# A change to a kernel

A Trainium2 kernel in raw Bass for eight cores. Each change is traced through the code before it is run; then its result is given, and at the end why.

## The kernel

This version passes the check below. Parts that the changes do not touch are left out, as marked.

~~~python
from contextlib import ExitStack
import concourse.bass as bass
from concourse import mybir
F32 = mybir.dt.float32
F32R = mybir.dt.float32r
I32 = mybir.dt.int32
BF16 = mybir.dt.bfloat16
ALU = mybir.AluOpType
ACT = mybir.ActivationFunctionType
AX = mybir.AxisListType.X
LN_EXP = "natural_log_exp_and_others"
NCORES = 8
P = 128
BALL, S, D = 16, 256, 128
B = BALL // NCORES
U = S // P
NT = B * U
TOK = NT * P
K = 64
EPS = 1e-5
class Scope:
    def __init__(self, nc, stack, prefix, sems):
        self.nc, self.stack, self.prefix, self.sems = nc, stack, prefix, sems
    def sb(self, name, shape, dt=F32):
        return self.stack.enter_context(self.nc.sbuf_tensor(f"{self.prefix}_{name}", shape, dt))
    def ps(self, name, shape, dt=F32):
        return self.stack.enter_context(self.nc.psum_tensor(f"{self.prefix}_{name}", shape, dt))
    def sem(self, name):
        self.sems.append(self.nc.alloc_semaphore(f"{self.prefix}_{name}"))
        return self.sems[-1]
def bcast(ap, n, where):
    return ap.unsqueeze(where).to_broadcast(list(ap.shape[:where]) + [n] + list(ap.shape[where:]))
def product(pe, out, lhsT, rhs):
    for n, (a, b) in enumerate(((0, 1), (1, 0), (0, 0))):
        mm = pe.matmul(out, lhsT(a), rhs(b), start=(n == 0), stop=(n == 2))
    return mm
def keep_busy(pe, out, operand, n):
    for _ in range(n):
        pe.matmul(out, operand, operand, start=True, stop=True)
# ... lines 40 to 46 left out
class Norm:
    def __init__(self, m, name, n, sems):
        self.n, self.sems = n, sems
# ... lines 50 to 53 left out
        self.base = sems.n_counted
# ... lines 55 to 59 left out
    def finish(self, dve):
        dve.wait_ge(self.sems.counted, self.base + self.n)
        for t in range(self.n):
            dve.bn_aggr(self.mv[:, t, :], self.stats[:, t, :]).then_inc(self.sems.counted, 1)
# ... lines 64 to 74 left out
class Weights:
# ... lines 76 to 85 left out
    def wait(self, eng, group):
        eng.wait_ge(self.loaded[group], 16 * len(self.groups[group]))
class CounterBuffers:
    PACK, BITS = 3, 7
    GROUPS = -(-K // PACK)
    BATCH = GROUPS // 2
# ... lines 92 to 103 left out
def row_counter(b, m, w, bias):
    NEVER = -1e30
    PACK, BITS, GROUPS, BATCH = b.PACK, b.BITS, b.GROUPS, b.BATCH
# ... lines 107 to 145 left out
    def unpack(dve):
        base = 11 + 2 * (BATCH + 1)
# ... lines 148 to 167 left out
class ExpertHalves:
    def __init__(self, keep, w):
        self.raw = [w["ge_wg"], w["ge_wu"]]
        _, self.experts, f = w.dram["ge_wg"].shape
# ... lines 172 to 174 left out
        self.xnT = keep.sb("rows_normed_T", [D, TOK])
# ... lines 176 to 194 left out
    def normalise(self, dve, norm, x, u):
        norm.ready(dve)
        for b in range(B):
            norm.tile(dve, self.xn[:, B * u + b, :], x[:, B * u + b, :], b).then_inc(self.xn_ready, 1)
    def turn(self, pe, ident, bank, u):
        pe.wait_ge(self.xn_ready, B * u + B)
        for b in range(B):
            mm = pe.transpose(bank[:, P * b : P * b + P], self.xn[:, B * u + b, :], ident[:, :])
        mm.then_inc(self.xn_turned, 1)
    def copy_turned(self, act, bank, u):
        some = slice(B * P * u, B * P * u + B * P)
# ... lines 206 to 208 left out
    def split(self, dve, u):
        some = slice(B * P * u, B * P * u + B * P)
# ... lines 211 to 213 left out
    def copy_high(self, act, i):
        n, some = self.parts[i]
        act.activation(self.halves[n][:, 0, some, :], self.raw[n][:, some, :], ACT.Copy).then_inc(self.high, 1)
    def subtract(self, dve, i):
        n, some = self.parts[i]
        dve.wait_ge(self.high, i + 1)
        dve.tensor_tensor(self.halves[n][:, 1, some, :], self.raw[n][:, some, :], self.halves[n][:, 0, some, :], ALU.subtract).then_inc(self.low, 1)
class CrossContext:
    H, HD = 16, 64
    HP = H // 2
# ... lines 224 to 227 left out
        self.valued = keep.sb("valued", [P, B, self.HP, D])
        self.mask_halves = keep.sb("mask_halves", [P, 2, NT, K], F32R)
        self.ident = keep.sb("ident_rounded", [P, P], F32R)
    def begin(self, m, banks):
        self.blocks = {n: m.sb(f"{n}_blocks", [P, B, self.HP, 2, K]) for n in ("key", "value")}
        self.banks = banks
# ... lines 234 to 244 left out
        pool.tensor_copy(self.ident[:, :], self.w["ident"][:, :]).then_inc(self.mask_low, 1)
    def project(self, pe, which):
# ... lines 247 to 250 left out
        weight = self.w["xa_wk" if which == "key" else "xa_wv"]
# ... lines 252 to 256 left out
    def copy_blocks(self, act, which, half):
        act.wait_ge(self.project_mm, (2 if which == "value" else 0) + half + 1)
        for e in range(2):
            src = self.banks[half].rearrange("p (c b k) -> p c b k", c=4, b=B)
            act.activation(self.blocks[which][:, :, 4 * half : 4 * half + 4, e, :].rearrange("p b c k -> p c b k"), src,
                           ACT.Identity, scale=self.w["ga_pmask"][:, e : e + 1]).then_inc(self.block_ready, 1)
    def fold(self, pe, j):
# ... lines 264 to 267 left out
        bank = self.banks[j % 2]
# ... lines 269 to 279 left out
    def copy_folded(self, act, j):
        act.wait_ge(self.fold_mm, j + 1)
        bank = self.banks[j % 2]
# ... lines 283 to 289 left out
class SelfBuffers:
    H, HD = 16, 64
    HP, Q = H // 2, B * H
    PP = P // BALL
    NALL = S // PP
    HT = NALL // U
    def __init__(self, nc, sems):
        H, HP, Q, HT, NALL = self.H, self.HP, self.Q, self.HT, self.NALL
# ... lines 298 to 313 left out
            self.xnT = m.sb("xnT", [D, 2, NT * P], F32R)
# ... lines 315 to 320 left out
            self.probsT = m.sb("probsT", [P, U, HT, 2 * Q])
            self.xall = m.sb("x_all", [P, NALL, D])
            self.qk = m.sb("queries", [D, S // 2, B, H, 2])
class GatheredKeys:
    H, HD = 16, 8
    HP, VW = H // 2, 2 * (HD + 1)
# ... lines 327 to 331 left out
def attentions(nc, block, stack, x, ident, w, sems, own_norm, all_norm, ga_norms, next_norms, bias, sa, gathered, halves, cross):
    H, HD, HP, Q, PP, NALL, HT = sa.H, sa.HD, sa.HP, sa.Q, sa.PP, sa.NALL, sa.HT
# ... lines 334 to 338 left out
    xall, xallT, xnT, ah, mh, qk, yT = sa.xall, sa.xallT, sa.xnT, sa.ah, sa.mh, sa.qk, sa.yT
    wqT, wkT, one, idle, ccol, qbias = sa.wqT, sa.wkT, sa.one, sa.idle, sa.ccol, sa.qbias
    spread, probsT, shifted, probs = sa.spread, sa.probsT, sa.shifted, sa.probs
# ... lines 342 to 344 left out
    IN = HT // 2
    banks = m.ps("banks", [P, 8, 512])
# ... lines 347 to 351 left out
    scored, soft, exp_ready, probsT_ready = (m.sem(n) for n in ("scored", "soft", "exp_ready", "probsT_ready"))
    attended, o_copied, projected, x_out = (m.sem(n) for n in ("attended", "o_copied", "projected", "x_out"))
# ... lines 354 to 380 left out
    GH, GD, GP, VW = gathered.H, gathered.HD, gathered.HP, gathered.VW
# ... lines 382 to 386 left out
    glogits = g.sb("logits", [P, GH, K])
# ... lines 388 to 390 left out
    gprobsT = g.sb("probsT", [P, 2, GP, P])
# ... lines 392 to 394 left out
    ps_s = banks[:, 4:6, :].rearrange("p n (h k) -> p (n h) k", k=K)
# ... lines 396 to 405 left out
    gscored, logits_ready, max_ready, shifted_ready = (g.sem(n) for n in ("scored", "logits_ready", "max_ready", "shifted_ready"))
    gexp_ready, probs_turned, gprobsT_ready = (g.sem(n) for n in ("exp_ready", "probs_turned", "probsT_ready"))
    gattended, rinv_ready, o_ready = g.sem("attended"), g.sem("rinv_ready"), g.sem("o_ready")
# ... lines 409 to 443 left out
    def _(pe):
# ... lines 445 to 454 left out
        def fold_queries(half):
            pe.wait_ge(qk_loaded[half], 32)
            for i in range(4):
                for n in (2 * half, 2 * half + 1):
                    h = heads[4 * n + i]
                    r, c = HD * (h % 2), h // 2
                    bank, at = place(h)
# ... lines 462 to 469 left out
        def turn(j):
            n, last = 4 * j // CT, (4 * j + 3) % CT
            pe.wait_ge(xn_ready, OWN_TILES * n + min(OWN_TILES, last + 1))
            if last >= OWN_TILES:
                pe.wait_ge(xn_pool, (CT - OWN_TILES) * n + last + 1 - OWN_TILES)
            if j >= 2:
                pe.wait_ge(xallT_ready, j - 1)
            else:
                pe.wait_ge(qbias_ready, 1)
            for i in range(4):
                mm = pe.transpose(psum_bank[x_bank[j % 2]][:, P * i : P * i + P], xall[:, 4 * j + i, :], ident[:, :])
            mm.then_inc(xn_turned, 1)
# ... lines 482 to 514 left out
        def scores(u, some):
# ... lines 516 to 562 left out
        def attend(u, half, some):
            for i in some:
                if i == 0 and half == 0:
                    pe.wait_ge(probsT_ready, u + 1)
                    if u:
                        pe.wait_ge(o_copied, 7)
                        pe.wait_ge(key_ready, 1)
                        pe.wait_ge(val_ready, 1)
                    else:
                        pe.wait_ge(m_ready, 4)
                if i == 0 and half == 1:
                    pe.wait_ge(o_copied, 8 * u + 1)
                for k in range(4):
                    rows, i_u = slice(2 * BALL * k, 2 * BALL * k + 2 * BALL), IN * half + i
                    mm = pe.matmul(psum_bank[o_banks[u][half][k]][:, 2 * Q * i : 2 * Q * i + 2 * Q], xall[rows, HT * u + i_u, :],
                                   probsT[rows, u, i_u, :], start=True, stop=True)
            if i == IN - 1:
                mm.then_inc(attended, 1)
# ... lines 581 to 626 left out
        def turn_probs(n, half):
            if half == 0:
                pe.wait_ge(gexp_ready, n + 1)
            if n:
                pe.wait_ge(gprobsT_ready, 2 * n + half - 1)
            elif half:
                pe.wait_ge(x_out, NT)
            for c in range(4 * half, 4 * half + 4):
                mm = pe.transpose(ps_p[:, c, :], gprobs[:, n % 2, P * c : P * c + P], ident[:, :])
            mm.then_inc(probs_turned, 1)
# ... lines 637 to 776 left out
        def copy_o(u, half, some=range(4)):
# ... lines 778 to 844 left out
        for half in range(2):
# ... lines 846 to 867 left out
    def _(dve):
# ... lines 869 to 901 left out
        def softmax(u):
            dve.wait_ge(scored, u + 1)
            logits = psum_bank[s_bank[u]].rearrange("p (g t) -> p g t", t=BALL)
# ... lines 905 to 924 left out
        def add(u):
            dve.wait_ge(y_turned, u + 1)
            some = slice(B * u, B * u + B)
# ... lines 928 to 937 left out
        def take_values():
            dve.wait_ge(val_mm, 1)
            dst = vals[:, :, :, :].rearrange("p b c (e w) -> p (b c) e w", e=2)[:, :, :, 0:GD]
            src = ps_v.rearrange("p b (c e d) -> p (b c) e d", e=2, d=GD)
# ... lines 942 to 963 left out
        def gather_add(u):
            dve.wait_ge(gprojected, u + 1)
            some = slice(B * u, B * u + B)
# ... lines 967 to 1004 left out
def gated_experts(nc, block, stack, x, ident, w, sems, norms, next_norms, halves, rows, done):
    E, F, TOP = 8, 256, 2
# ... lines 1007 to 1013 left out
    xnT, xT = halves.xnT, halves.xT
    gt = m.sb("gate", [P, 16, NT, E])
    gs = m.sb("gate_stats", [P, 14, NT])
    weight = m.sb("weight", [P, NT, E])
# ... lines 1018 to 1020 left out
    ps_y = [m.ps(f"ps_y{n}", [P, NT, D]) for n in range(3)]
    ps_l = m.ps("ps_l", [P, 512])
    logits_mm = m.sem("logits_mm")
    gated, gate_root, gate_exp = m.sem("gated"), m.sem("gate_root"), m.sem("gate_exp")
# ... lines 1025 to 1092 left out
    def _(dve):
# ... lines 1094 to 1114 left out
        def choose(n, step):
# ... lines 1116 to 1125 left out
            dve.tensor_tensor(pick, mark, bcast(first, E, 2), ALU.is_equal).then_inc(gated, 1)
# ... lines 1127 to 1130 left out
        def weigh():
# ... lines 1132 to 1135 left out
            dve.tensor_reduce(gs[:, 9, :], g(13), AX, ALU.add).then_inc(gated, 1)
            dve.wait_ge(gated, 24)
            dve.tensor_scalar(gs[:, 10, :], gs[:, 9, :], EPS, None, ALU.add).then_inc(gated, 1)
            dve.wait_ge(gated, 25)
            dve.reciprocal(gs[:, 11, :], gs[:, 10, :]).then_inc(gated, 1)
            dve.wait_ge(gated, 26)
            dve.tensor_tensor(weight[:, :, :], g(13), bcast(gs[:, 11, :], E, 2), ALU.mult).then_inc(gated, 1)
# ... lines 1143 to 1151 left out
        def add(e):
# ... lines 1153 to 1155 left out
            if e == 0:
                dve.tensor_tensor(x[:, :, :], x[:, :, :], ps_y[0][:, :, :], ALU.add).then_inc(added, 1)
            else:
                for t in range(NT):
                    op = dve.scalar_tensor_tensor(x[:, t, :], ps_y[e % 3][:, t, :], weight[:, t, e - 1 : e], x[:, t, :], ALU.mult, ALU.add)
# ... lines 1161 to 1171 left out
        for u in range(U):
            dve.wait_ge(last_mm, u + 1)
            for t in range(B * u, B * u + B):
                dve.scalar_tensor_tensor(x[:, t, :], ps_y[(NE - 1 + u) % 3][:, t, :], weight[:, t, NE - 2 : NE - 1], x[:, t, :],
                                         ALU.mult, ALU.add).then_inc(last_added, 1)
            for t in range(B * u, B * u + B):
                dve.wait_ge(last_added, t + 1)
                next_norms[u].count(dve, x[:, t, :], t % B)
            next_norms[u].finish(dve)
        for u in range(U):
            rows.normalise(dve, next_norms[u], x, range(B * u, B * u + B))
# ... lines 1183 to 1189 stand in the diff
    FAR = -120.0
    m = Scope(nc, stack, "ss", sems)
    dirs = "fb"
    m.sb("rows_kept", [P, 2, NT, D])
    xnT = rows.xnT
    rows.begin(m)
    pad = m.sb("padded", [P, DIRS, CH, B, S + TAPS - 1])
    acc = m.sb("convolved", [P, DIRS, CH, B, S])
    xs = m.sb("xs", [P, DIRS, CH, B, S])
    cs = m.sb("c_rows", [P, DIRS, NT * P])
    sz = m.sb("silu_z", [P, DIRS, NT, INNER])
    xb = m.sb("x_and_b", [P, DIRS, NT, INNER + STATE])
    sc = m.sb("scores", [P, DIRS, NT, P])
    small = m.sb("small", [P, 10, DIRS, NT, HEADS])
    aneg = m.sb("a_neg", [P, DIRS, HEADS])
    ow = m.sb("out_w", [P, DIRS, 2, D])
# ... lines 1206 to 1219 left out
    y_out = m.sb("y_out", [P, DIRS, NT, D])
    ssq = m.sb("sum_squares", [P, DIRS, NT])
    mean = m.sb("mean_square", [P, DIRS, NT])
    ln_mean = m.sb("ln_mean", [P, DIRS, NT])
    rms = m.sb("inverse_rms", [P, DIRS, NT])
    padded = m.sem("padded")
    in_mm, in_ready, z_mm, z_ready, dt_ready = (m.sem(n) for n in ("in_mm", "in_ready", "z_mm", "z_ready", "dt_ready"))
    own_tap, dt_mm = m.sem("own_tap"), m.sem("dt_mm")
    conv, xs_ready, c_mm, c_ready = (m.sem(n) for n in ("conv", "xs_ready", "c_mm", "c_ready"))
    g_mm, g_ready, turned_in, xb_ready = (m.sem(n) for n in ("g_mm", "g_ready", "turned_in", "xb_ready"))
    prep, a_sem, masked_ready, d_mm, ex_ready = (m.sem(n) for n in ("prep", "act_prep", "a_masked_ready", "d_mm", "ex_ready"))
    edge_ready, u_ready, mt_ready, ud_ready = (m.sem(n) for n in ("edge_ready", "u_ready", "mt_ready", "ud_ready"))
    state_mm, state_ready, inter_mm, inter_ready = (m.sem(n) for n in ("state_mm", "state_ready", "inter_mm", "inter_ready"))
# ... lines 1233 to 1242 stand in the diff
    inclusive = lambda d: w[f"{dirs[d]}_inclusive"]
    conv_w, conv_b = lambda d: w[f"{dirs[d]}_conv_w"], lambda d: w[f"{dirs[d]}_conv_b"]
    dt, a = small[:, 8, :, :, :], small[:, 9, :, :, :]
    def tile(v, q):
        d, b = v // B, v % B
        return d, U * b + (1 - q if d else q)
# ... lines 1249 to 1253 left out
    @block.gpsimd
    def _(pool):
        for d in range(DIRS):
            pool.memset(pad[:, d, :, :, hole(d) : hole(d) + TAPS - 1], 0.0).then_inc(padded, 1)
        w.wait(pool, "ss")
        pool.wait_ge(prep, 9)
        def mask_decays(v, q):
# ... lines 1261 to 1263 left out
            pool.tensor_tensor(an[:, q, :, :], bcast(inclusive(d)[:, :], HEADS, 1), bcast(a[:, d, g, :], P, 2), ALU.mult).then_inc(masked_ready, 1)
        def skip(v, q):
            d, g = tile(v, q)
            if v:
                pool.wait_ge(y2_ready, 2 * v + q - 1)
            pool.wait_ge(xb_ready, NT * d + g + 1)
            view = xb[:, d, g, 0:INNER].rearrange("p (h d) -> p h d", h=HEADS)
            pool.tensor_tensor(xd[:, q, :, :], view, bcast(w["ss_dp"][:, d, :], HEADDIM, 2), ALU.mult).then_inc(xd_ready, 1)
        mask_decays(0, 0)
        mask_decays(0, 1)
        for v in range(NV):
# ... lines 1275 to 1280 left out
    def _(pe):
        w.wait(pe, "ss")
        def project(d):
            win = w[f"{dirs[d]}_in"]
            for c in range(CH):
# ... lines 1286 to 1288 left out
                pe.matmul(ps_in[c][:, :], win[:, INNER + P * c : INNER + P * c + P], xnT[:, :], start=True, stop=True).then_inc(in_mm, 1)
# ... lines 1290 to 1344 left out
        def carry(v, q):
            d, g = tile(v, q)
            if q == 0:
                if v:
                    pe.wait_ge(inter_ready, v)
                pe.wait_ge(ud_ready, v + 1)
                pe.matmul(ps_s[0:STATE, 0:INNER], xb[:, d, g, INNER:], ud[:, :, :], start=True, stop=True).then_inc(state_mm, 1)
            else:
                pe.wait_ge(state_ready, v + 1)
                pe.matmul(ps_s[:, INNER : 2 * INNER], cs[0:STATE, d, P * g : P * g + P], st[:, :], start=True, stop=True).then_inc(inter_mm, 1)
        def turn(v, q):
            n = 2 * v + q
            pe.wait_ge(y3_ready, n + 1)
            if v:
                pe.wait_ge(out_ready, n - 1)
            for c in range(2):
                mm = pe.transpose(ps_t[q][:, P * c : P * c + P], y3[:, q, P * c : P * c + P], ident[:, :])
            mm.then_inc(turned, 1)
        def out(v, q):
            pe.wait_ge(yT_ready, 2 * v + q + 1)
            for c in range(2):
                mm = pe.matmul(ps_t[q][:, INNER : INNER + D], yT[:, q, c, :], ow[:, v // B, c, :], start=(c == 0), stop=(c == 1))
            mm.then_inc(out_mm, 1)
        pe.wait_ge(prep, 9)
        pe.wait_ge(z_ready, 2 * DIRS)
        pe.wait_ge(in_ready, DIRS * CH)
        pe.wait_ge(own_tap, DIRS * CH)
# ... lines 1372 to 1383 left out
        for v in range(NV):
# ... lines 1385 to 1390 left out
            if v:
                turn(v - 1, 1)
            if v < NV - 1:
# ... lines 1394 to 1397 left out
            if v == 0:
                pe.wait_ge(xb_ready, DIRS * NT)
                pe.wait_ge(g_ready, DIRS)
            within(v, 1)
            turn(v, 0)
            if v < NV - 1:
# ... lines 1404 to 1415 stand in the diff
        act.activation(aneg[:, :, :], w["ss_a_log"][:, :, :], ACT.Exp).then_inc(a_sem, 1)
        act.wait_ge(prep, 4)
        act.activation(small[:, 3, :, :, :], small[:, 2, :, :, :], ACT.Exp, scale=-1.0).then_inc(a_sem, 1)
        act.wait_ge(a_sem, 2)
        act.activation(small[:, 4, :, :, :], small[:, 3, :, :, :], ACT.Ln, bias=1.0).then_inc(a_sem, 1)
        act.preload_act_table(ACT.Silu)
        act.wait_ge(padded, DIRS)
        def copy_projections(d):
            for c in range(CH):
                act.wait_ge(in_mm, CH * d + c + 1)
                act.activation(pad[:, d, c, :, first(d) : first(d) + S], ps_in[c][:, :].rearrange("p (b s) -> p b s", b=B), ACT.Copy).then_inc(in_ready, 1)
                act.activation(acc[:, d, c, :, :], ps_in[c][:, :].rearrange("p (b s) -> p b s", b=B), ACT.Identity,
                               scale=conv_w(d)[:, c, TAPS - 1 : TAPS], bias=conv_b(d)[:, c : c + 1]).then_inc(own_tap, 1)
# ... lines 1429 to 1431 left out
        def features(d, c):
            act.wait_ge(conv, (TAPS - 1) * (CH * d + c + 1))
            act.activation(xs[:, d, c, :, :], acc[:, d, c, :, :], ACT.Silu).then_inc(xs_ready, 1)
        def copy_c(d):
            act.wait_ge(c_mm, d + 1)
            act.activation(cs[:, d, :], ps_c[:, :], ACT.Copy).then_inc(c_ready, 1)
        def copy_turned(d, g):
            act.wait_ge(turned_in, NT * d + g + 1)
            act.activation(xb[:, d, g, :], ps_turned[d][g % 2][:, 0 : INNER + STATE], ACT.Copy).then_inc(xb_ready, 1)
# ... lines 1441 to 1453 left out
        def decays(v, q):
# ... lines 1455 to 1458 left out
            act.activation(ex[:, q, :, :], ps_d[q][:, :].rearrange("p (h i) -> p h i", h=HEADS), ACT.Exp).then_inc(ex_ready, 1)
            if v:
                act.wait_ge(ud_ready if q == 0 else inter_ready, v)
            act.activation(eb[:, q, :], ps_e[:, 0:HEADS], ACT.Exp).then_inc(edge_ready, 1)
        def copy_state(v):
# ... lines 1464 to 1466 left out
            act.activation(st[:, :], ps_s[0:STATE, 0:INNER], ACT.Copy).then_inc(state_ready, 1)
# ... lines 1468 to 1471 left out
        def copy_gated(v, q):
# ... lines 1473 to 1476 left out
            act.activation(yT[:, q, :, :], ps_t[q][:, 0:INNER].rearrange("p (c j) -> p c j", c=2), ACT.Copy).then_inc(yT_ready, 1)
        def invert_rms(d, some, n):
            act.wait_ge(meant, n)
            act.activation(ln_mean[:, d, some], mean[:, d, some], ACT.Ln).then_inc(inv, 1)
            act.wait_ge(inv, 2 * n - 1)
            act.activation(rms[:, d, some], ln_mean[:, d, some], ACT.Exp, scale=-0.5).then_inc(inv, 1)
# ... lines 1483 to 1489 stand in the diff
            act.activation(y_out[:, d, g, :], ps_t[q][:, INNER : INNER + D], ACT.Copy).then_inc(out_ready, 1)
        decays(0, 0)
        copy_c(1)
        copy_turned(1, 0)
        copy_turned(1, 1)
        decays(0, 1)
        for v in range(NV - 1):
# ... lines 1497 to 1512 left out
        copy_state(NV - 1)
        square(NV - 2, 1)
        copy_gated(NV - 2, 1)
        invert_rms(*pair(NV - 2), NV - 1)
        square(NV - 1, 0)
        copy_out(NV - 2, 1)
        copy_gated(NV - 1, 0)
        invert_rms(*single(NV - 1, 0), NV)
# ... lines 1521 to 1528 left out
    def _(dve):
        w.wait(dve, "ss")
        def convolve(d):
            for c in range(CH):
                dve.wait_ge(in_ready, CH * d + c + 1)
                dve.wait_ge(own_tap, CH * d + c + 1)
                for n in range(TAPS - 1):
                    at = TAPS - 1 - n if d else n
                    src, dst = pad[:, d, c, :, at : at + S], acc[:, d, c, :, :]
                    if n:
                        dve.wait_ge(conv, (TAPS - 1) * (CH * d + c) + n)
                    dve.scalar_tensor_tensor(dst, src, conv_w(d)[:, c, n : n + 1], dst, ALU.mult, ALU.add).then_inc(conv, 1)
        def mask_scores(d):
            dve.wait_ge(g_mm, d + 1)
            dve.tensor_tensor(sc[:, d, :, :], ps_c[:, :].rearrange("p (g i) -> p g i", g=NT), bcast(inclusive(d)[:, :], NT, 1), ALU.mult).then_inc(g_ready, 1)
        dve.wait_ge(dt_mm, 1)
        dve.tensor_copy(small[:, 7, :, :, :].rearrange("p d g h -> p g d h"),
                        ps_dt[:, 0 : DIRS * NT * HEADS].rearrange("p (g d h) -> p g d h", d=DIRS, h=HEADS)).then_inc(dt_ready, 1)
# ... lines 1547 to 1594 left out
        def gate(v, q):
            d, g = tile(v, q)
            n = 2 * v + q
            if q == 1:
                dve.wait_ge(added, v + 1)
            else:
                dve.wait_ge(xd_ready, n + 1)
            skip = y1[:, :] if q else flat(xd[:, 0, :, :])
            dve.wait_ge(y_mm, n + 1)
            dve.tensor_tensor(y2[:, q, :], ps_y[q][:, 0:INNER], skip, ALU.add).then_inc(y2_ready, 1)
            dve.wait_ge(y2_ready, n + 1)
            if v:
                dve.wait_ge(turned, n - 1)
                dve.wait_ge(sq_ready, n - 1)
            dve.tensor_tensor(y3[:, q, :], y2[:, q, :], sz[:, d, g, :], ALU.mult).then_inc(y3_ready, 1)
# ... lines 1610 to 1637 left out
        for v in range(NV - 1):
            for q in range(2):
# ... lines 1640 to 1642 left out
                if v == 0 and q == 0:
                    mask_scores(1)
                    dve.wait_ge(g_ready, DIRS)
# ... lines 1646 to 1665 left out
class Rows:
    def __init__(self, keep):
        self.xn = keep.sb("rows", [P, NT, D])
        self.xnT = keep.sb("rows_T", [D, TOK])
# ... lines 1670 to 1672 left out
    def normalise(self, dve, norm, x, tiles):
        norm.ready(dve)
        for i, t in enumerate(tiles):
            norm.tile(dve, self.xn[:, t, :], x[:, t, :], i).then_inc(self.ready, 1)
    def turn(self, pe, ident, bank, tiles):
        self.n_ready += len(tiles)
        pe.wait_ge(self.ready, self.n_ready)
        for i, t in enumerate(tiles):
            mm = pe.transpose(bank[:, P * i : P * i + P], self.xn[:, t, :], ident[:, :])
        mm.then_inc(self.turned, 1)
    def copy(self, act, bank, columns):
        self.n_turned += 1
        act.wait_ge(self.turned, self.n_turned)
        act.activation(columns, bank[:, 0 : B * P].rearrange("p (i q) -> p i q", q=P), ACT.Copy).then_inc(self.xnT_ready, 1)
class ThresholdExperts:
    E, THRESHOLD = 8, 0.1
    G = NT // 2
    STEPS = 11
    def __init__(self, m, x, ident, w, norms, small, large):
        E = self.E
        self.x, self.ident, self.w, self.norms = x, ident, w, norms
        self.ps_t, self.ps_l = small
        self.ps_e = large
        self.xn = m.sb("te_xn", [P, NT, D])
        self.xnT = m.sb("te_xnT", [D, NT, P])
        self.gt = m.sb("te_gate", [P, 5, NT, E])
        self.gs = m.sb("te_gate_stats", [P, 6, NT])
# ... lines 1700 to 1716 stand in the diff
        pe.wait_ge(self.xn_ready, self.G * g + self.G)
        for i, t in enumerate(self.tiles(g)):
            mm = pe.transpose(self.ps_t[g][:, P * i : P * i + P], self.xn[:, t, :], self.ident[:, :])
        mm.then_inc(self.xn_turned, 1)
    def gate_logits(self, pe, g):
        self.w.wait(pe, "te")
        pe.wait_ge(self.xnT_ready, g + 1)
# ... lines 1724 to 1740 stand in the diff
        mm.then_inc(self.bias_mm, 1)
    def invert(self, act, g):
        self.norms[g].invert(act)
    def copy_turned(self, act, g):
        act.wait_ge(self.xn_turned, g + 1)
        act.activation(self.xnT[:, self.some(g), :], self.ps_t[g][:, 0 : self.G * P].rearrange("p (t q) -> p t q", q=P), ACT.Copy).then_inc(self.xnT_ready, 1)
    def exp(self, act, g):
        act.wait_ge(self.gated, self.STEPS * g + 3)
        act.activation(self.gt[:, 2, self.some(g), :], self.gt[:, 1, self.some(g), :], ACT.Exp).then_inc(self.gate_exp, 1)
# ... lines 1750 to 1811 stand in the diff
    xnT = rows.xnT[:, :].rearrange("d (t q) -> d t q", q=P)
    rowmax = m.sb("rowmax", [P, 2, H])
    shifted = m.sb("shifted", [P, 2, H, K])
    probs = m.sb("probs", [P, 2, H, K])
# ... lines 1816 to 1823 stand in the diff
    scored, max_ready, shifted_ready = (m.sem(n) for n in ("scored", "max_ready", "shifted_ready"))
    exp_ready, summed, rinv_ready, normed_ready = (m.sem(n) for n in ("exp_ready", "summed", "rinv_ready", "normed_ready"))
    probs_turned, probsT_ready, attended, x_out = (m.sem(n) for n in ("probs_turned", "probsT_ready", "attended", "x_out"))
    last_normed = m.sem("last_normed_ready")
    te = ThresholdExperts(m, x, ident, w, next_norms,
                          [(ps_s[1][:, 8 * n : 8 * n + 8, :].rearrange("p h k -> p (h k)"), ps_y[n]) for n in range(2)],
                          [ps_s[0][:, :, :].rearrange("p (e f) k -> p e (f k)", f=2), ps_a2])
    def scale(eng, n, done):
        i = n % 2
        eng.wait_ge(rinv_ready, n + 1)
        if n >= 2:
            eng.wait_ge(probs_turned, 2 * (n - 2) + 2)
        eng.tensor_tensor(normed[:, i, :].rearrange("p (h k) -> p h k", h=H), probs[:, i, :, :], bcast(rinv[:, i, :], K, 2),
                          ALU.mult).then_inc(done, 1)
    @block.gpsimd
# ... lines 1839 to 1853 stand in the diff
                               start=False, stop=True)
            mm.then_inc(scored, 1)
        def turn_probs(n):
            pe.wait_ge(*((last_normed, 1) if n == NT - 1 else (normed_ready, n + 1)))
            if n:
                pe.wait_ge(probsT_ready, 2 * n)
            for c in range(HP):
# ... lines 1861 to 1893 stand in the diff
        def exp(n):
            act.wait_ge(shifted_ready, n + 1)
            if n >= 2:
# ... lines 1897 to 1907 stand in the diff
            copy_probs(n)
            if n + 2 < NT:
                exp(n + 2)
        te.invert(act, 0)
# ... lines 1912 to 1922 stand in the diff
            i = n % 2
            dve.wait_ge(scored, n + 1)
            if n >= 2:
                dve.wait_ge(exp_ready, n - 1)
            dve.tensor_reduce(rowmax[:, i, :], ps_s[i][:, :, :], AX, ALU.max).then_inc(max_ready, 1)
            dve.wait_ge(max_ready, n + 1)
            dve.tensor_tensor(shifted[:, i, :, :], ps_s[i][:, :, :], bcast(rowmax[:, i, :], K, 2), ALU.subtract).then_inc(shifted_ready, 1)
        def invert(n):
# ... lines 1931 to 1935 left out
            dve.tensor_reduce(rowsum[:, i, :], probs[:, i, :, :], AX, ALU.add).then_inc(summed, 1)
            dve.wait_ge(summed, n + 1)
            dve.reciprocal(rinv[:, i, :], rowsum[:, i, :]).then_inc(rinv_ready, 1)
        def add(n):
            dve.wait_ge(attended, n + 1)
            dve.tensor_tensor(x[:, n, :], x[:, n, :], ps_y[n % 2][:, 0:D], ALU.add).then_inc(x_out, 1)
            dve.wait_ge(x_out, n + 1)
            next_norms[n // te.G].count(dve, x[:, n, :], n % te.G)
# ... lines 1944 to 1948 left out
        shift(3)
        invert(2)
        add(0)
        invert(3)
        scale(dve, NT - 1, last_normed)
        add(1)
# ... lines 1955 to 1971 stand in the diff
GROUPS = {
    "own": ("x", "ident"),
    "sa_bq": ("sa_bq",),
    "sa_vp": ("sa_wvT", "sa_wp", "sa_bv", "sa_bp"),
    "idx": ("idx",),
# ... lines 1977 to 1982 left out
    "te": ("te_gw", "te_gb", "te_ew", "te_eb"),
}
def decoder(nc, dram, out_dram):
    sems = []
    with ExitStack() as stack:
        m = Scope(nc, stack, "g", sems)
        w = Weights(m, dram, GROUPS)
        x, ident = w["x"], w["ident"]
        stored = m.sem("stored")
# ... lines 1992 to 1997 left out
        xa_norms = [Norm(m, f"xa{b}", U, norm_sems) for b in range(B)]
        norm = {}
        for n in ("te0", "te1"):
            norm[n] = Norm(m, n, NT // 2, norm_sems)
        def run(stage, *args):
            with ExitStack() as own, nc.Block() as block:
                stage(nc, block, own, x, ident, w, stage_sems, *args)
# ... lines 2005 to 2009 left out
        bias = m.sb("row_bias", [P, NT, K])
        sa = SelfBuffers(nc, sems)
        with ExitStack() as until_cross:
            cross = CrossContext(Scope(nc, until_cross, "xa", sems), w)
            with ExitStack() as under_experts:
                rows = Rows(Scope(nc, under_experts, "g", sems))
            with ExitStack() as until_experts:
                halves = ExpertHalves(Scope(nc, until_experts, "ge", sems), w)
                gathered = GatheredKeys(Scope(nc, until_experts, "ga", sems))
                halves.xT = Scope(nc, until_experts, "ge", sems).sb("rows_T_halves", [D, 2, TOK], F32R)
                run(attentions, own_norm, all_norm, ga_norms, ge_norms, bias, sa, gathered, halves, cross)
# ... lines 2021 to 2028 stand in the diff
    import concourse.bacc as bacc
    from concourse.bass_utils import run_bass_kernel_spmd
    c = np.ascontiguousarray
    rows = lambda v: c(np.broadcast_to(v[None], (P,) + v.shape))
    cols = lambda v: c(v.reshape(-1, P).T)
# ... lines 2034 to 2037 left out
    tiles = lambda v: c(v.reshape((B, U, P) + v.shape[2:]).transpose(2, 1, 0, 3).reshape(P, NT, v.shape[2]))
# ... lines 2039 to 2043 left out
    shared = {
# ... lines 2045 to 2051 left out
        "ga_pmask": (k[:, None] // K == np.arange(2)[None]).astype(np.float32),
# ... lines 2053 to 2057 left out
        "ge_order": rows(np.arange(8, 0, -1, dtype=np.float32)),
# ... lines 2059 to 2090 left out
~~~

## The check

Each version is built for the chip and then run in the instruction-level simulator with its race detector on. The run must end, and the outputs must be finite and agree with the reference within bounds. A version can fail by a data race, a semaphore race, a deadlock, NaN or inf, wrong values, a read of memory that it has not written, or a refusal by the build. The simulator fills memory that was never written with NaN and refuses most reads of bytes that still belong to an earlier tile.

## Change 1, to the kernel above

~~~diff
--- before.py
+++ after.py
@@ -1183,7 +1183,11 @@
 INNER, STATE, TAPS, HEADS = 256, 64, 4, 4
 HEADDIM = INNER // HEADS
 CONV = INNER + 2 * STATE
-def state_space(nc, block, stack, x, ident, w, sems, next_norms, rows):
+def put_mask(pe, cross, banks, n):
+    for half in range(2):
+        for part in range(2):
+            pe.matmul(banks[half], cross.ident[:, :], bcast(cross.mask_halves[:, part, n, :], 8, 1), start=(part == 0), stop=False)
+def state_space(nc, block, stack, x, ident, w, sems, next_norms, rows, cross, ps_scores):
     CH = CONV // P
     DIRS = 2
     NV = DIRS * B
@@ -1233,10 +1237,12 @@
     y_mm, y2_ready, y3_ready, xd_ready = (m.sem(n) for n in ("y_mm", "y2_ready", "y3_ready", "xd_ready"))
     sq_ready, turned, yT_ready, out_mm, out_ready = (m.sem(n) for n in ("sq_ready", "turned", "yT_ready", "out_mm", "out_ready"))
     meant, inv, added, summed = m.sem("meant"), m.sem("inverted"), m.sem("added"), m.sem("summed")
-    banks = [m.ps(f"ps{n}", [P, 512]) for n in range(8)]
+    banks = [ps_scores[n // 2][:, 8 * (n % 2) : 8 * (n % 2) + 8, :].rearrange("p h k -> p (h k)") for n in range(4)]
+    banks += [m.ps(f"ps{n}", [P, 512]) for n in range(4, 8)]
     ps_in, ps_z, ps_dt, ps_c = banks[0:3], banks[3:5], banks[5], banks[6]
     ps_turned = [[banks[7], banks[5]], [banks[7], banks[3]]]
     ps_d, ps_y, ps_e, ps_s, ps_t = banks[0:2], banks[2:4], banks[4], banks[5], banks[6:8]
+    turned_rows = [ps_s, ps_e]
     hole = lambda d: S if d else 0
     first = lambda d: 0 if d else TAPS - 1
     strict = lambda d: w[f"{dirs[d]}_strict"]
@@ -1404,12 +1410,17 @@
                 decays(v + 1, 1)
             out(v, 0)
         turn(NV - 1, 1)
+        pe.wait_ge(ex_ready, DIRS * NT)
+        put_mask(pe, cross, [ps_scores[0][:, 8 * half : 8 * half + 8, :] for half in range(2)], 0)
+        out(NV - 1, 1)
+        pe.wait_ge(y2_ready, DIRS * NT)
+        put_mask(pe, cross, [ps_scores[1][:, 8 * half : 8 * half + 8, :] for half in range(2)], 1)
+        pe.wait_ge(edge_ready, DIRS * NT)
         keep_busy(pe, ps_e[:, 0:P], ident[:, :], 2)
-        out(NV - 1, 1)
-        keep_busy(pe, ps_e[:, 0:P], ident[:, :], 5)
-        rows.turn(pe, ident, banks[0], [B * q for q in range(U)])
-        rows.turn(pe, ident, banks[1], [B * q + 1 for q in range(U)])
-        keep_busy(pe, ps_e[:, 0:P], ident[:, :], 4)
+        pe.wait_ge(inter_ready, NV)
+        rows.turn(pe, ident, turned_rows[0], [B * q for q in range(U)])
+        rows.turn(pe, ident, turned_rows[1], [B * q + 1 for q in range(U)])
+        keep_busy(pe, ps_t[0][:, 384:512], ident[:, :], 4)
     @block.scalar
     def _(act):
         w.wait(act, "ss")
@@ -1483,7 +1494,7 @@
         def invert_rows(b):
             next_norms[b].invert(act)
         def copy_rows(b):
-            rows.copy(act, banks[b], rows.xnT[:, :].rearrange("d (u b q) -> d b u q", b=B, u=U)[:, b, :, :])
+            rows.copy(act, turned_rows[b], rows.xnT[:, :].rearrange("d (u b q) -> d b u q", b=B, u=U)[:, b, :, :])
         def copy_out(v, q):
             d, g = tile(v, q)
             act.wait_ge(out_mm, 2 * v + q + 1)
@@ -1700,17 +1711,20 @@
         self.weight = m.sb("te_weight", [P, NT, E])
         self.wT = m.sb("te_weightT", [E, NT, P])
         self.acc = m.sb("te_acc", [P, 2, NT, D])
+        self.bias = m.sb("te_bias", [P, NT, D])
+        self.both = m.sb("te_both", [P, NT, D])
         self.xn_ready, self.xn_turned, self.xnT_ready = (m.sem(f"te_{n}") for n in ("xn_ready", "xn_turned", "xnT_ready"))
         self.logits_mm, self.gated, self.gate_exp = (m.sem(f"te_{n}") for n in ("logits_mm", "gated", "gate_exp"))
         self.turned, self.wT_ready, self.expert_mm = (m.sem(f"te_{n}") for n in ("turned", "wT_ready", "expert_mm"))
-        self.summed, self.bias_mm, self.biased, self.x_out = (m.sem(f"te_{n}") for n in ("summed", "bias_mm", "biased", "x_out"))
+        self.summed, self.bias_mm, self.bias_ready = (m.sem(f"te_{n}") for n in ("summed", "bias_mm", "bias_ready"))
+        self.both_ready, self.x_out, self.last_out = (m.sem(f"te_{n}") for n in ("both_ready", "x_out", "last_x_out"))
     def tiles(self, g):
         return range(self.G * g, self.G * g + self.G)
     def some(self, g):
         return slice(self.G * g, self.G * g + self.G)
     def store(self, sp, out_dram, stored):
         for t in range(NT):
-            sp.wait_ge(self.x_out, t + 1)
+            sp.wait_ge(*((self.last_out, 1) if t == NT - 1 else (self.x_out, t + 1)))
             sp.dma_start(out_dram[:, t, :], self.x[:, t, :]).then_inc(stored, 16)
         sp.wait_ge(stored, 16 * NT)
     def turn(self, pe, g):
@@ -1724,17 +1738,18 @@
         for i, t in enumerate(self.tiles(g)):
             mm = pe.matmul(self.ps_l[g][:, self.E * i : self.E * i + self.E], self.xnT[:, t, :], self.w["te_gw"][:, :], start=True, stop=True)
         mm.then_inc(self.logits_mm, 1)
-    def experts(self, pe, t):
-        if t >= 2:
+    def experts(self, pe, t, n):
+        if t >= 2 and n == 0:
             pe.wait_ge(self.summed, self.E * (t - 1))
-        for n in range(2):
-            mm = pe.matmul(self.ps_e[t % 2][:, 4 * n : 4 * n + 4, :], self.xnT[:, t, :], self.w["te_ew"][:, 512 * n : 512 * n + 512], start=True, stop=True)
-        mm.then_inc(self.expert_mm, 1)
-    def biases(self, pe, g):
+        mm = pe.matmul(self.ps_e[t % 2][:, 4 * n : 4 * n + 4, :], self.xnT[:, t, :], self.w["te_ew"][:, 512 * n : 512 * n + 512], start=True, stop=True)
+        if n:
+            mm.then_inc(self.expert_mm, 1)
+    def turn_weights(self, pe, g):
         pe.wait_ge(self.gated, self.STEPS * (g + 1))
         for i, t in enumerate(self.tiles(g)):
             mm = pe.transpose(self.ps_l[g][0 : self.E, P + P * i : 2 * P + P * i], self.weight[:, t, :], self.ident[:, :])
         mm.then_inc(self.turned, 1)
+    def biases(self, pe, g):
         pe.wait_ge(self.wT_ready, g + 1)
         for i, t in enumerate(self.tiles(g)):
             mm = pe.matmul(self.ps_t[g][:, 256 + D * i : 256 + D * i + D], self.wT[:, t, :], self.w["te_eb"][:, :], start=True, stop=True)
@@ -1750,62 +1765,76 @@
     def copy_weights(self, act, g):
         act.wait_ge(self.turned, g + 1)
         act.activation(self.wT[:, self.some(g), :], self.ps_l[g][0 : self.E, P : P + self.G * P].rearrange("p (t q) -> p t q", q=P), ACT.Copy).then_inc(self.wT_ready, 1)
+    def copy_biases(self, act, g):
+        act.wait_ge(self.bias_mm, g + 1)
+        act.activation(self.bias[:, self.some(g), :], self.ps_t[g][:, 256 : 256 + self.G * D].rearrange("p (t d) -> p t d", d=D), ACT.Copy).then_inc(self.bias_ready, 1)
+    def add_up(self, pool, t):
+        pool.wait_ge(self.summed, self.E * (t + 1))
+        pool.tensor_tensor(self.both[:, t, :], self.acc[:, 0, t, :], self.acc[:, 1, t, :], ALU.add).then_inc(self.both_ready, 1)
+        pool.wait_ge(self.both_ready, t + 1)
+        pool.wait_ge(self.bias_ready, t // self.G + 1)
+        pool.tensor_tensor(self.x[:, t, :], self.both[:, t, :], self.bias[:, t, :], ALU.add).then_inc(self.x_out, 1)
     def statistics(self, dve, g):
         self.norms[g].finish(dve)
     def normalise(self, dve, g):
         self.norms[g].ready(dve)
         for i, t in enumerate(self.tiles(g)):
             self.norms[g].tile(dve, self.xn[:, t, :], self.x[:, t, :], i).then_inc(self.xn_ready, 1)
-    def gate(self, dve, g):
+    def gate(self, dve, g, k):
         E, gated, base = self.E, self.gated, self.STEPS * g
         gt = lambda n: self.gt[:, n, self.some(g), :]
         gs = lambda n: self.gs[:, n, self.some(g)]
-        self.w.wait(dve, "te")
-        dve.wait_ge(self.logits_mm, g + 1)
-        dve.tensor_tensor(gt(0), self.ps_l[g][:, 0 : self.G * E].rearrange("p (g e) -> p g e", e=E), bcast(self.w["te_gb"][:, :], self.G, 1), ALU.add).then_inc(gated, 1)
-        dve.wait_ge(gated, base + 1)
-        dve.tensor_reduce(gs(0), gt(0), AX, ALU.max).then_inc(gated, 1)
-        dve.wait_ge(gated, base + 2)
-        dve.tensor_tensor(gt(1), gt(0), bcast(gs(0), E, 2), ALU.subtract).then_inc(gated, 1)
-        dve.wait_ge(self.gate_exp, g + 1)
-        dve.tensor_reduce(gs(1), gt(2), AX, ALU.add).then_inc(gated, 1)
-        dve.wait_ge(gated, base + 4)
-        dve.reciprocal(gs(2), gs(1)).then_inc(gated, 1)
-        dve.wait_ge(gated, base + 5)
-        dve.tensor_tensor(gt(3), gt(2), bcast(gs(2), E, 2), ALU.mult).then_inc(gated, 1)
-        dve.wait_ge(gated, base + 6)
-        dve.scalar_tensor_tensor(gt(4), gt(3), self.THRESHOLD, gt(3), ALU.is_ge, ALU.mult).then_inc(gated, 1)
-        dve.wait_ge(gated, base + 7)
-        dve.tensor_reduce(gs(3), gt(4), AX, ALU.add).then_inc(gated, 1)
-        dve.wait_ge(gated, base + 8)
-        dve.scalar_tensor_tensor(gs(4), gs(3), 0.0, gs(3), ALU.is_equal, ALU.add).then_inc(gated, 1)
-        dve.wait_ge(gated, base + 9)
-        dve.reciprocal(gs(5), gs(4)).then_inc(gated, 1)
-        dve.wait_ge(gated, base + 10)
-        dve.tensor_tensor(self.weight[:, self.some(g), :], gt(4), bcast(gs(5), E, 2), ALU.mult).then_inc(gated, 1)
-        dve.wait_ge(gated, base + 11)
-    def sum(self, dve, t):
-        E = self.E
-        dve.wait_ge(self.expert_mm, t + 1)
-        for e in range(E):
-            into, src = self.acc[:, e % 2, t, :], self.ps_e[t % 2][:, e, :]
-            if e == 0:
-                op = dve.scalar_tensor_tensor(into, src, self.weight[:, t, 0:1], self.x[:, t, :], ALU.mult, ALU.add)
-            elif e == 1:
-                op = dve.tensor_scalar(into, src, self.weight[:, t, 1:2], None, ALU.mult)
-            else:
-                dve.wait_ge(self.summed, E * t + e - 1)
-                op = dve.scalar_tensor_tensor(into, src, self.weight[:, t, e : e + 1], into, ALU.mult, ALU.add)
-            op.then_inc(self.summed, 1)
-    def finish(self, dve, g):
-        dve.wait_ge(self.summed, self.E * self.G * (g + 1))
-        dve.wait_ge(self.bias_mm, g + 1)
-        dve.tensor_tensor(self.acc[:, 0, self.some(g), :], self.acc[:, 0, self.some(g), :],
-                          self.ps_t[g][:, 256 : 256 + self.G * D].rearrange("p (t d) -> p t d", d=D), ALU.add).then_inc(self.biased, 1)
-        dve.wait_ge(self.biased, g + 1)
-        for t in self.tiles(g):
-            dve.tensor_tensor(self.x[:, t, :], self.acc[:, 0, t, :], self.acc[:, 1, t, :], ALU.add).then_inc(self.x_out, 1)
-def cross_attention(nc, block, stack, x, ident, w, sems, next_norms, cross, rows, out_dram, stored):
+        if k == 0:
+            dve.wait_ge(self.logits_mm, g + 1)
+            logits = self.ps_l[g][:, 0 : self.G * E].rearrange("p (g e) -> p g e", e=E)
+            op = dve.tensor_tensor(gt(0), logits, bcast(self.w["te_gb"][:, :], self.G, 1), ALU.add)
+        else:
+            dve.wait_ge(gated, base + k)
+        if k == 1:
+            op = dve.tensor_reduce(gs(0), gt(0), AX, ALU.max)
+        elif k == 2:
+            op = dve.tensor_tensor(gt(1), gt(0), bcast(gs(0), E, 2), ALU.subtract)
+        elif k == 3:
+            dve.wait_ge(self.gate_exp, g + 1)
+            op = dve.tensor_reduce(gs(1), gt(2), AX, ALU.add)
+        elif k == 4:
+            op = dve.reciprocal(gs(2), gs(1))
+        elif k == 5:
+            op = dve.tensor_tensor(gt(3), gt(2), bcast(gs(2), E, 2), ALU.mult)
+        elif k == 6:
+            op = dve.scalar_tensor_tensor(gt(4), gt(3), self.THRESHOLD, gt(3), ALU.is_ge, ALU.mult)
+        elif k == 7:
+            op = dve.tensor_reduce(gs(3), gt(4), AX, ALU.add)
+        elif k == 8:
+            op = dve.scalar_tensor_tensor(gs(4), gs(3), 0.0, gs(3), ALU.is_equal, ALU.add)
+        elif k == 9:
+            op = dve.reciprocal(gs(5), gs(4))
+        elif k == 10:
+            op = dve.tensor_tensor(self.weight[:, self.some(g), :], gt(4), bcast(gs(5), E, 2), ALU.mult)
+        op.then_inc(gated, 1)
+    def sum(self, dve, t, e):
+        E, g = self.E, t // self.G
+        if e == 0:
+            dve.wait_ge(self.expert_mm, t + 1)
+            dve.wait_ge(self.gated, self.STEPS * (g + 1))
+        elif e >= 2:
+            dve.wait_ge(self.summed, E * t + e - 1)
+        into, src, scale = self.acc[:, e % 2, t, :], self.ps_e[t % 2][:, e, :], self.weight[:, t, e : e + 1]
+        if e == 0:
+            op = dve.scalar_tensor_tensor(into, src, scale, self.x[:, t, :], ALU.mult, ALU.add)
+        elif e == 1 and t == NT - 1:
+            dve.wait_ge(self.bias_ready, g + 1)
+            op = dve.scalar_tensor_tensor(into, src, scale, self.bias[:, t, :], ALU.mult, ALU.add)
+        elif e == 1:
+            op = dve.tensor_scalar(into, src, scale, None, ALU.mult)
+        else:
+            op = dve.scalar_tensor_tensor(into, src, scale, into, ALU.mult, ALU.add)
+        op.then_inc(self.summed, 1)
+    def finish(self, dve):
+        t = NT - 1
+        dve.wait_ge(self.summed, self.E * NT)
+        dve.tensor_tensor(self.x[:, t, :], self.acc[:, 0, t, :], self.acc[:, 1, t, :], ALU.add).then_inc(self.last_out, 1)
+def cross_attention(nc, block, stack, x, ident, w, sems, next_norms, cross, rows, ps_scores, out_dram, stored):
     H, HP = cross.H, cross.HP
     m = Scope(nc, stack, "xa", sems)
     m.sb("rows_kept", [P, 2, NT, D])
@@ -1816,8 +1845,8 @@
     rowsum = m.sb("rowsum", [P, 2, H])
     rinv = m.sb("rinv", [P, 2, H])
     normed = m.sb("normed", [P, 2, H * K])
-    probsT = m.sb("probsT", [P, HP, P])
-    ps_s = [m.ps(f"ps_s{n}", [P, H, K]) for n in range(2)]
+    probsT = m.sb("probsT", [P, 2, HP, P])
+    ps_s = ps_scores
     ps_a2 = m.ps("ps_a", [P, HP, P])
     ps_a = [ps_a2[:, HP // 2 * n : HP // 2 * n + HP // 2, :] for n in range(2)]
     ps_y = [m.ps(f"ps_y{n}", [P, 512]) for n in range(2)]
@@ -1839,15 +1868,10 @@
     def _(pool):
         for n in range(NT - 1):
             scale(pool, n, normed_ready)
+        for t in range(NT - 1):
+            te.add_up(pool, t)
     @block.tensor
     def _(pe):
-        def put_mask(n):
-            if n >= 2:
-                pe.wait_ge(shifted_ready, n - 1)
-            for half in range(2):
-                for part in range(2):
-                    pe.matmul(ps_s[n % 2][:, 8 * half : 8 * half + 8, :], cross.ident[:, :], bcast(cross.mask_halves[:, part, n, :], 8, 1),
-                              start=(part == 0), stop=False)
         def scores(n):
             for half in range(2):
                 mm = pe.matmul(ps_s[n % 2][:, 8 * half : 8 * half + 8, :], xnT[:, n, :], cross.keyed[:, n % B, 8 * half : 8 * half + 8, :],
@@ -1861,33 +1885,44 @@
                 mm = pe.transpose(ps_a2[:, c, :], normed[:, n % 2, P * c : P * c + P], ident[:, :])
                 if c % 4 == 3:
                     mm.then_inc(probs_turned, 1)
-        def attend(n):
+        def attend(n, half):
+            if n >= 2 and half == 0:
+                pe.wait_ge(x_out, n - 1)
+            pe.wait_ge(probsT_ready, 2 * n + half + 1)
+            for c in range(4 * half, 4 * half + 4):
+                mm = pe.matmul(ps_y[n % 2][:, 0:D], probsT[:, n % 2, c, :], cross.valued[:, n % B, c, :], start=(c == 0), stop=(c == HP - 1))
+            if half:
+                mm.then_inc(attended, 1)
+        for n in range(NT):
             if n >= 2:
-                pe.wait_ge(x_out, n - 1)
-            for c in range(HP):
-                if c % 4 == 0:
-                    pe.wait_ge(probsT_ready, 2 * n + c // 4 + 1)
-                mm = pe.matmul(ps_y[n % 2][:, 0:D], probsT[:, c, :], cross.valued[:, n % B, c, :], start=(c == 0), stop=(c == HP - 1))
-            mm.then_inc(attended, 1)
-        for n in range(NT):
-            put_mask(n)
+                pe.wait_ge(shifted_ready, n - 1)
+                put_mask(pe, cross, [ps_s[n % 2][:, 8 * half : 8 * half + 8, :] for half in range(2)], n)
             scores(n)
         for n in range(NT - 1):
             turn_probs(n)
-            attend(n)
-        turn_probs(NT - 1)
+            attend(n, 0)
+            if n == NT - 2:
+                turn_probs(NT - 1)
+            attend(n, 1)
         pe.wait_ge(shifted_ready, NT)
         te.turn(pe, 0)
-        attend(NT - 1)
+        attend(NT - 1, 0)
         te.gate_logits(pe, 0)
-        te.experts(pe, 0)
+        attend(NT - 1, 1)
+        te.experts(pe, 0, 0)
+        te.experts(pe, 0, 1)
         pe.wait_ge(probsT_ready, 2 * NT)
-        te.experts(pe, 1)
+        te.experts(pe, 1, 0)
+        te.turn(pe, 1)
+        te.experts(pe, 1, 1)
+        te.gate_logits(pe, 1)
+        te.turn_weights(pe, 0)
         te.biases(pe, 0)
-        te.turn(pe, 1)
-        te.gate_logits(pe, 1)
-        te.experts(pe, 2)
-        te.experts(pe, 3)
+        te.experts(pe, 2, 0)
+        te.experts(pe, 2, 1)
+        te.experts(pe, 3, 0)
+        te.turn_weights(pe, 1)
+        te.experts(pe, 3, 1)
         te.biases(pe, 1)
     @block.scalar
     def _(act):
@@ -1897,11 +1932,11 @@
                 act.wait_ge(normed_ready, n - 1)
             act.activation(probs[:, n % 2, :, :], shifted[:, n % 2, :, :], ACT.Exp).then_inc(exp_ready, 1)
         def copy_probs(n):
-            if n:
-                act.wait_ge(attended, n)
+            if n >= 2:
+                act.wait_ge(attended, n - 1)
             for half in range(2):
                 act.wait_ge(probs_turned, 2 * n + half + 1)
-                act.activation(probsT[:, 4 * half : 4 * half + 4, :], ps_a[half], ACT.Copy).then_inc(probsT_ready, 1)
+                act.activation(probsT[:, n % 2, 4 * half : 4 * half + 4, :], ps_a[half], ACT.Copy).then_inc(probsT_ready, 1)
         exp(0)
         exp(1)
         for n in range(NT - 1):
@@ -1912,11 +1947,13 @@
         copy_probs(NT - 1)
         te.copy_turned(act, 0)
         te.exp(act, 0)
-        te.copy_weights(act, 0)
         te.invert(act, 1)
         te.copy_turned(act, 1)
+        te.copy_weights(act, 0)
         te.exp(act, 1)
+        te.copy_biases(act, 0)
         te.copy_weights(act, 1)
+        te.copy_biases(act, 1)
     @block.vector
     def _(dve):
         def shift(n):
@@ -1955,17 +1992,27 @@
         te.statistics(dve, 0)
         te.normalise(dve, 0)
         add(2)
-        te.gate(dve, 0)
+        w.wait(dve, "te")
+        for k in range(3):
+            te.gate(dve, 0, k)
         add(3)
         te.statistics(dve, 1)
-        te.sum(dve, 0)
+        for k in range(3, 8):
+            te.gate(dve, 0, k)
         te.normalise(dve, 1)
-        te.sum(dve, 1)
-        te.finish(dve, 0)
-        te.gate(dve, 1)
-        te.sum(dve, 2)
-        te.sum(dve, 3)
-        te.finish(dve, 1)
+        for k in range(8, te.STEPS):
+            te.gate(dve, 0, k)
+        for e in range(te.E):
+            te.sum(dve, 0, e)
+        for e in range(te.E):
+            te.sum(dve, 1, e)
+            te.gate(dve, 1, e)
+        for k in range(te.E, te.STEPS):
+            te.gate(dve, 1, k)
+        for t in (2, 3):
+            for e in range(te.E):
+                te.sum(dve, t, e)
+        te.finish(dve)
     @block.sync
     def _(sp):
         te.store(sp, out_dram, stored)
@@ -2021,8 +2068,11 @@
                 done = list(stage_sems)
                 stage_sems.clear()
                 run(gated_experts, ge_norms, ss_norms, halves, rows, done)
-            run(state_space, xa_norms, rows)
-            run(cross_attention, [norm["te0"], norm["te1"]], cross, rows, out_dram, stored)
+            with ExitStack() as late:
+                keep = Scope(nc, late, "late", sems)
+                ps_scores = [keep.ps(f"scores{n}", [P, cross.H, K]) for n in range(2)]
+                run(state_space, xa_norms, rows, cross, ps_scores)
+                run(cross_attention, [norm["te0"], norm["te1"]], cross, rows, ps_scores, out_dram, stored)
         wipe(sems + stage_sems)
 def kernel(**inp):
     import numpy as np
~~~

### Trace

1. Hunks in order.
 - `put_mask` becomes a module function, and `state_space` takes `cross, ps_scores`.
 - `banks[0:4]` become views of `ps_scores`; `turned_rows = [ps_s, ps_e]`.
 - The PE tail of `state_space` gains masks 0 and 1, four waits and moved `keep_busy`; `copy_rows` reads `turned_rows`.
 - `ThresholdExperts` gains `bias`, `both`, `bias_ready`, `both_ready`, `last_out`, and loses `biased`.
 - `experts` splits by half, `turn_weights` leaves `biases`, and `copy_biases` and `add_up` are new.
 - `gate` and `sum` become stepwise; `finish` handles tile 3 only.
 - `probsT` gets two slots and `attend` splits by half; the PE, ACT, DVE and Pool orders change.
 - `decoder` allocates `ps_scores` around both stages.

2. PSUM space. `[P, 16, 64]` fp32 is 4096 B, two banks, so two tensors take four. `state_space` adds `ps4..ps7`, 8 in all. `cross_attention` adds `ps_a` (8*128*4 = 4096 B, two banks) and two `ps_y`, again 8. Each half `8*64*4` = 2048 B is exactly one bank, so `banks[0..3]` are whole banks.

3. Do masks 0 and 1 overwrite live PSUM? Mask 0 writes `ps_d` (banks 0, 1) after `pe.wait_ge(ex_ready, DIRS * NT)` = 8. `ex_ready` rises once per (v, q), 4*2 = 8, when the ACT Exp of `ps_d[q]` completes. Mask 1 writes `ps_y` after `y2_ready` 8, raised by the add that reads `ps_y[q]`; 8 gates. The last needed `gate` precedes `turn(NV-1,1)` through `y3_ready` anyway, so neither wait can hang.

4. Do the masks survive until `scores`? After mask 0 the PE writes `ps_t[1]` (bank 7), `ps_e` (4), `ps_s` (5) and `ps_t[0]` (6), never 0 to 3. The Trainium skill's PSUM page says `first_mm` clears only its own bank's bits, and that VectorE and ScalarE do not change bits. In the next block `scores(0)` and `scores(1)` come first on these banks with `start=False, stop=True`, so both add onto the mask. For n = 2, 3 the loop waits `shifted_ready` 1, 2 and sets the mask itself, as the removed inner function did. `cross.ident` and `cross.mask_halves` are kept in `until_cross`; their shown Pool work lies in the attention stage, an earlier block.

5. Reused banks for the row transposes. `ps_e` is taken after `edge_ready` 8, once per `decays`. `ps_s` is taken after `inter_ready` NV = 4; `carry` itself relies on `inter_ready` v before overwriting `ps_s`. `state_ready` precedes `inter_mm`, so the state copy is also over. `copy_rows` reads the same two views. The last `keep_busy` writes `ps_t[0]` columns 384:512, the bank ACT reads in `copy_gated(3,0)` and DVE in its last adds: could they collide? By then `rows.turn` has waited for all four normalised rows, which need the final outputs, hence those reads. The lines joining `out_mm` to the norms are left out, but the data dependence goes through them.

6. `probsT[:, n % 2]`. `copy_probs(2)` waits `attended` 1, so attend 0 is done with slot 0; `copy_probs(3)` waits 2, freeing slot 1. `attend(n,0)` waits `probsT_ready` 2n+1, and half 1 waits 2n+2. At n = 2 the PE runs `attend(2,0)`, `turn_probs(3)`, `attend(2,1)`. `turn_probs(3)` needs `last_normed` and `probsT_ready` 6. DVE's `scale(3)` follows `add(0)` and needs only `attended` 1 and `probs_turned` 4, and ACT's `copy_probs(2)` needs `attended` 1, so there is no cycle. The interposed transposes go to `ps_a2`, another bank from `ps_y[0]`, so the open sum is untouched.

7. Could `gate_logits(0)`, now between the halves of `attend(3)`, break a sum or meet a reader? It writes `ps_l[0]`, the second half of `ps_s[1]`; the open group is in `ps_y[1]`. `add(2)` reads `ps_y[0]` and is issued after `normalise(0)`. `gate_logits` waits for the `te` weights and `xnT_ready` 1, and the PE has already waited `shifted_ready` NT, past the last DVE read of `ps_s[1]`.

8. Gate counts. Each `gate(g,k)` raises `gated` once; k ≥ 1 waits 11g+k. `exp` waits 3 and 14, the count after k = 2. `gate(1,0)` follows `gate(0,10)`. The old closing wait on 11 moves to `sum(t,0)`: 11 for tiles 0, 1 and 22 for tiles 2, 3.

9. Hang search at the tail.
 - DVE `add(3)` needs `attended` 4: PE `attend(3,1)` after `gate_logits(0)`, which needs ACT `copy_probs(3)` and `copy_turned(0)`; none needs `add(3)`.
 - `turn(1)` needs `xn_ready` 4, from `normalise(1)`; ACT `invert(1)` sits after `exp(0)`, satisfied by `gated` 3.
 - `sum(1,0)` needs `expert_mm` 2; `gate(1,0)` needs `logits_mm` 2, both before PE's wait on `gated` 11, already reachable.
 - `gate(1,3)` needs ACT `exp(1)`, behind `copy_weights(0)`, which needs only `turn_weights(0)`.
 - `experts(2,0)` waits `summed` 8 and `experts(3,0)` waits 16; `turn_weights(1)` waits 22. DVE reaches all of these before `sum(2,0)` blocks on `expert_mm` 3.
 - `sum(3,1)` waits `bias_ready` 2, after `biases(1)`, which needs no sum of tile 3.

10. Tail banks. `experts(1,0)` enters `ps_a2` after `probsT_ready` 8. `biases(0)` enters `ps_t[0]` after `wT_ready` 1, with `copy_turned(0)` over. `biases(1)` waits `wT_ready` 2, whose copy comes after `copy_turned(1)` on ACT. `turn_weights(g)` follows `gated` 11(g+1), past the DVE read of `ps_l[g]`. `gate_logits(1)` follows `normalise(1)`, hence `add(3)`.

11. Pool and outputs. `add_up(t)` waits `summed` 8(t+1), then `both_ready` t+1 and `bias_ready` 1, 1, 2. All operands are SBUF fp32, legal for Pool. DVE's reads of `x[:, t]` are over, since `sum(t,0)` counted. Tiles 0 to 2 give acc0 + acc1 + bias; tile 3 puts the bias in acc1 at e = 1 and `finish` waits 32. `store` waits `x_out` 1, 2, 3, then `last_out` 1. Every increment of each semaphore comes from one engine.

12. Growth is 2048 B each for `bias` and `both`, plus 4096 B for `probsT`; net two more semaphores. Both totals depend on lines left out, and both additions are small.

13. The riskiest new access is the masks left open in PSUM across two blocks. The waits on `ex_ready` and `y2_ready`, together with no later write to banks 0 to 3, protect their contents. The forecast is a pass.

Verdict before the run: it passes the check (chance of passing: 82 in 100).

### Result

The version passed the check. It also gave the right result on a Trainium2 chip.

## Why change 1 passed

A near version read memory that it had not written, or went out of bounds:

~~~text
RuntimeError: Attempt to read data for psum tensor xa_ps_s0 (id: 18) accessed memory that's potentially conflicting with
  - ss_ps0 (line 27, 
~~~

From that version to this one:

~~~diff
--- before.py
+++ after.py
@@ -1188,5 +1188,5 @@
         for part in range(2):
             pe.matmul(banks[half], cross.ident[:, :], bcast(cross.mask_halves[:, part, n, :], 8, 1), start=(part == 0), stop=False)
-def state_space(nc, block, stack, x, ident, w, sems, next_norms, rows, cross):
+def state_space(nc, block, stack, x, ident, w, sems, next_norms, rows, cross, ps_scores):
     CH = CONV // P
     DIRS = 2
@@ -1238,5 +1238,6 @@
     sq_ready, turned, yT_ready, out_mm, out_ready = (m.sem(n) for n in ("sq_ready", "turned", "yT_ready", "out_mm", "out_ready"))
     meant, inv, added, summed = m.sem("meant"), m.sem("inverted"), m.sem("added"), m.sem("summed")
-    banks = [m.ps(f"ps{n}", [P, 512]) for n in range(8)]
+    banks = [ps_scores[n // 2][:, 8 * (n % 2) : 8 * (n % 2) + 8, :].rearrange("p h k -> p (h k)") for n in range(4)]
+    banks += [m.ps(f"ps{n}", [P, 512]) for n in range(4, 8)]
     ps_in, ps_z, ps_dt, ps_c = banks[0:3], banks[3:5], banks[5], banks[6]
     ps_turned = [[banks[7], banks[5]], [banks[7], banks[3]]]
@@ -1410,10 +1411,9 @@
             out(v, 0)
         turn(NV - 1, 1)
-        as_heads = lambda bank: bank[:, :].rearrange("p (h k) -> p h k", h=8)
         pe.wait_ge(ex_ready, DIRS * NT)
-        put_mask(pe, cross, [as_heads(banks[n]) for n in (0, 1)], 0)
+        put_mask(pe, cross, [ps_scores[0][:, 8 * half : 8 * half + 8, :] for half in range(2)], 0)
         out(NV - 1, 1)
         pe.wait_ge(y2_ready, DIRS * NT)
-        put_mask(pe, cross, [as_heads(banks[n]) for n in (2, 3)], 1)
+        put_mask(pe, cross, [ps_scores[1][:, 8 * half : 8 * half + 8, :] for half in range(2)], 1)
         pe.wait_ge(edge_ready, DIRS * NT)
         keep_busy(pe, ps_e[:, 0:P], ident[:, :], 2)
@@ -1835,5 +1835,5 @@
         dve.wait_ge(self.summed, self.E * NT)
         dve.tensor_tensor(self.x[:, t, :], self.acc[:, 0, t, :], self.acc[:, 1, t, :], ALU.add).then_inc(self.last_out, 1)
-def cross_attention(nc, block, stack, x, ident, w, sems, next_norms, cross, rows, out_dram, stored):
+def cross_attention(nc, block, stack, x, ident, w, sems, next_norms, cross, rows, ps_scores, out_dram, stored):
     H, HP = cross.H, cross.HP
     m = Scope(nc, stack, "xa", sems)
@@ -1847,5 +1847,5 @@
     normed = m.sb("normed", [P, 2, H * K])
     probsT = m.sb("probsT", [P, 2, HP, P])
-    ps_s = [m.ps(f"ps_s{n}", [P, H, K]) for n in range(2)]
+    ps_s = ps_scores
     ps_a2 = m.ps("ps_a", [P, HP, P])
     ps_a = [ps_a2[:, HP // 2 * n : HP // 2 * n + HP // 2, :] for n in range(2)]
@@ -2069,6 +2069,9 @@
                 stage_sems.clear()
                 run(gated_experts, ge_norms, ss_norms, halves, rows, done)
-            run(state_space, xa_norms, rows, cross)
-            run(cross_attention, [norm["te0"], norm["te1"]], cross, rows, out_dram, stored)
+            with ExitStack() as late:
+                keep = Scope(nc, late, "late", sems)
+                ps_scores = [keep.ps(f"scores{n}", [P, cross.H, K]) for n in range(2)]
+                run(state_space, xa_norms, rows, cross, ps_scores)
+                run(cross_attention, [norm["te0"], norm["te1"]], cross, rows, ps_scores, out_dram, stored)
         wipe(sems + stage_sems)
 def kernel(**inp):
~~~

The easiest place to break is the mask that one stage leaves in PSUM for the next. `put_mask` writes it with `start=(part == 0), stop=False` at the end of `state_space`, and `scores` in `cross_attention` adds onto it with `start=False`. That holds only if both stages use the same banks under the same tensor. The lines that secure this are `ps_scores = [keep.ps(f"scores{n}", [P, cross.H, K]) for n in range(2)]`, entered around both `run` calls, and `ps_s = ps_scores`.

The near version allocated `ss_ps0` and its neighbours inside `state_space` and `xa_ps_s0` anew inside `cross_attention`. The message reports a read for `xa_ps_s0` of memory that conflicts with `ss_ps0`: the bytes still belonged to the earlier tensor. The reading instruction is not named; it is likely the first accumulating matmul of `scores(0)`. The ownership rule comes from the stated check and the message, not from a skill page. Whether the near version would have given right values on a chip is not run.

Inside `state_space`, `pe.wait_ge(ex_ready, DIRS * NT)` and `pe.wait_ge(y2_ready, DIRS * NT)` keep the masks off banks 0 to 3 until the last ACT and DVE reads. The PE then writes only banks 4 to 7 before the scores.

The trace in hindsight. The forecast was right. Step 4 decided it, with step 2 for the bank map: the mask survives because later matmuls stay off banks 0 to 3 and `scores` continues the group. Step 4 followed the bank contents and never stated the ownership rule, that the tensor must be the same one; step 1 only noted that `decoder` allocates `ps_scores` around both stages. Two steps are loosely worded, without effect on the verdict. Step 4 says that after mask 0 the PE never writes banks 0 to 3, but mask 1 itself then writes banks 2 and 3; it leaves mask 0's banks 0 and 1 alone. Step 6 says that `scale(3)` needs only `attended` 1 and `probs_turned` 4, but it also waits for `rinv_ready` 4, which `invert(3)` raises just before it on DVE. Steps 5 and 12 rested on left-out lines, for the link from `out_mm` to the norms and for the space totals.

To carry over. When an accumulation group is opened in one stage and continued in another, check that both stages use one PSUM tensor whose allocation spans both, and that nothing writes its banks in between.
